# A change to a kernel

A Trainium2 kernel in Tile for eight cores. Each change is traced through the code before it is run; then its result is given, and at the end why.

## The inputs

From the reference program:

~~~python
kernel_name = 'mk_vit_tower_cls_d1_tok_img1024_r4_600986'
~~~

The reference program's inputs, by name, type and shape, before any split over the cores:

~~~text
x: bfloat16 [16, 512, 256, 4]
cls_tok: bfloat16 [1, 1, 256]
L0_tok_W0: bfloat16 [512, 256]
L0_tok_W1: bfloat16 [512, 256]
L0_tok_Wo: bfloat16 [256, 512]
L0_attn_w_q: bfloat16 [256, 256]
L0_attn_w_k: bfloat16 [256, 256]
L0_attn_w_v: bfloat16 [256, 256]
L0_attn_w_o: bfloat16 [256, 256]
L0_ffn_gate_w: bfloat16 [256, 8]
L0_ffn_gate_up_w: bfloat16 [8, 256, 1024]
L0_ffn_down_w: bfloat16 [8, 512, 256]
~~~

## The kernel

This version passes the check below.

~~~python
from contextlib import ExitStack
import concourse.bass as bass
import concourse.tile as tile
from concourse import mybir
from concourse.masks import make_identity
F32 = mybir.dt.float32
BF = mybir.dt.bfloat16
H16 = mybir.dt.float16
I32 = mybir.dt.int32
I16 = mybir.dt.int16
U32 = mybir.dt.uint32
ALU = mybir.AluOpType
ACTF = mybir.ActivationFunctionType
AX = mybir.AxisListType
NB = 15
PW = 130
NROW = 1026
RNDF = 12582912.0
RND16 = 1536.0
SAFE = 40.0
def input_shard_spec():
    return {"x": (("core_a", "core_b", "hbm"), None, None, None)}
def kernel(tc: tile.TileContext, ins: dict, outs: list) -> None:
    nc = tc.nc
    out = outs[0]
    x = ins["x"]
    V, S, G, T = nc.vector, nc.scalar, nc.gpsimd, nc.tensor
    st = ExitStack()
    with st:
        cp = st.enter_context(tc.sbuf_pool(name="const", bufs=1))
        bp = st.enter_context(tc.sbuf_pool(name="batch", bufs=2))
        wp = st.enter_context(tc.sbuf_pool(name="work", bufs=2))
        pss = st.enter_context(tc.psum_pool(name="pss", bufs=2))
        pso = st.enter_context(tc.psum_pool(name="pso", bufs=1))
        psa = st.enter_context(tc.psum_pool(name="psa", bufs=1))
        psm = st.enter_context(tc.psum_pool(name="psm", bufs=2))
        ist = ExitStack()
        ip = ist.enter_context(tc.sbuf_pool(name="init", bufs=1))
        def pm(shape, dt=F32):
            return psm.tile(shape, dt, name="pm")
        def pa(shape, dt=F32):
            return psa.tile(shape, dt, name="pa")
        def po_(shape, dt=F32):
            return pso.tile(shape, dt, name="po")
        def ps(shape, dt=F32):
            return pss.tile(shape, dt, name="sc")
        xbig = [ip.tile([128, 4, 256, 4], BF, name=f"xbig{b}") for b in range(2)]
        wraw = {}
        wall = ip.tile([128, 4, 2, 256], BF, name="wall")
        gw = cp.tile([128, 2, 8], BF, name="gw")
        clsr = cp.tile([2, 256], BF, name="clsr")
        def load(dst, src):
            nc.sync.dma_start(out=dst, in_=src)
        def load_x(h):
            load(xbig[0][:, 2 * h:2 * h + 2], x[0, h * 256:h * 256 + 256].rearrange("(t p) d e -> p t d e", p=128))
        def load_w(nm):
            wraw[nm] = ip.tile([128, 4, 256], BF, name=nm)
            load(wraw[nm][:], ins["L0_tok_" + nm][:, :].rearrange("(t p) d -> p t d", p=128))
        load_w("W0")
        load_x(0)
        load_w("W1")
        load_x(1)
        for i, nm in enumerate(("q", "k", "v")):
            load(wall[:, i], ins["L0_attn_w_" + nm][:, :].rearrange("(t p) d -> p t d", p=128))
        wraw["Wo"] = ip.tile([128, 2, 512], BF, name="Wo")
        load(wraw["Wo"][:], ins["L0_tok_Wo"][:, :].rearrange("(t p) e -> p t e", p=128))
        for k in range(2):
            load(clsr[k:k + 1], ins["cls_tok"][0])
        load(wall[:, 3], ins["L0_attn_w_o"][:, :].rearrange("(t p) d -> p t d", p=128))
        load(gw[:], ins["L0_ffn_gate_w"][:, :].rearrange("(t p) e -> p t e", p=128))
        load(xbig[1][:], x[1].rearrange("(t p) d e -> p t d e", p=128))
        gup = cp.tile([128, 8, 2, 1024], BF, name="gup")
        dwn = cp.tile([128, 8, 4, 256], BF, name="dwn")
        for e in range(0, 8, 2):
            load(gup[:, e:e + 2], ins["L0_ffn_gate_up_w"][e:e + 2].rearrange("e (t p) h -> p e t h", p=128))
            load(dwn[:, e:e + 2], ins["L0_ffn_down_w"][e:e + 2].rearrange("e (t p) d -> p e t d", p=128))
        idb = cp.tile([128, 128], BF, name="idb")
        make_identity(nc, idb[:])
        warm = cp.tile([1, 1], F32, name="warm")
        V.memset(warm[:], 0.0)
        S.activation(warm[:], warm[:], ACTF.Exp)
        idh = cp.tile([128, 128], H16, name="idh")
        V.tensor_copy(idh[:], idb[:])
        ones = cp.tile([128, 128], F32, name="ones")
        V.memset(ones[:], 1.0)
        onesq = cp.tile([128, 128], BF, name="onesq")
        V.memset(onesq[:], 1.0)
        mrnd = cp.tile([128, 1], F32, name="mrnd")
        V.memset(mrnd[:], -RND16)
        mhalf = cp.tile([128, 5], F32, name="mhalf")
        V.memset(mhalf[:], -0.5)
        hm4 = cp.tile([128, 4], F32, name="hm4")
        G.memset(hm4[:], 1.0)
        G.affine_select(out=hm4[:], in_=hm4[:], compare_op=ALU.is_ge, fill=0.0, base=0, pattern=[[-32, 4]], channel_multiplier=1)
        G.affine_select(out=hm4[:], in_=hm4[:], compare_op=ALU.is_ge, fill=0.0, base=31, pattern=[[32, 4]], channel_multiplier=-1)
        hsel = cp.tile([128, 4, 16], BF, name="hsel")
        G.memset(hsel[:], 0.0)
        for g in range(4):
            G.tensor_copy(hsel[:, g, 4 * g:4 * g + 4], hm4[:])
        mask16 = cp.tile([16, 16, 32], BF, name="mask16")
        G.memset(mask16[:], 1.0)
        G.affine_select(out=mask16[:], in_=mask16[:], compare_op=ALU.is_equal, fill=0.0, base=0, pattern=[[1, 16], [0, 32]],
                        channel_multiplier=-1)
        sel16 = cp.tile([16, 16, 32], BF, name="sel16")
        G.affine_select(out=sel16[:], in_=mask16[:], compare_op=ALU.is_equal, fill=0.0, base=-16, pattern=[[0, 16], [1, 32]],
                        channel_multiplier=0)
        wz = cp.tile([128, 512], BF, name="wz")
        V.memset(wz[:], 0.0)
        pw = pm([128, 512])
        for i in range(8):
            T.matmul(pw[:], wz[:, 0:128], wz[:], start=True, stop=True)
        Kmt = cp.tile([128, 2, 4, 512], BF, name="Km")
        V.memset(Kmt[:], 0.0)
        Km = [Kmt[:, 0], Kmt[:, 1]]
        def transpose_weight(src, nt, nk, name, eng, pm):
            dst = cp.tile([128, nk, nt * 128], BF, name=name)
            p = pm([128, nk, nt, 128], BF)
            for t_ in range(nt):
                for k in range(nk):
                    T.transpose(p[:, k, t_], src[:, t_, k * 128:(k + 1) * 128], idb[:])
            eng(dst[:].rearrange("p k e -> p (k e)"), p[:].rearrange("p k t e -> p (k t e)"))
            return dst
        W0T = transpose_weight(wraw["W0"], 4, 2, "W0T", V.tensor_copy, pa)
        W1T = transpose_weight(wraw["W1"], 4, 2, "W1T", V.tensor_copy, po_)
        def aff(eng, out_, in_, scale, bias=None):
            if eng is S:
                S.activation(out_, in_, ACTF.Identity, scale=scale, bias=0.0 if bias is None else bias)
            elif bias is None:
                eng.tensor_scalar(out_, in_, scale, None, ALU.mult)
            else:
                eng.tensor_scalar(out_, in_, scale, bias, ALU.mult, ALU.add)
        def copy(eng, out_, in_):
            (S.copy if eng is S else eng.tensor_copy)(out_, in_)
        def pow_rsqrt(dst, src, n):
            with tc.high_priority():
                G.tensor_tensor(dst, src, mhalf[:, 0:n], op=ALU.pow)
        def bcast_sum(wm, main, wc, cls, n):
            p = pm([128, n])
            T.matmul(p[:], wm, main, start=True, stop=False)
            T.matmul(p[:], wc, cls, start=False, stop=True)
            return p
        def quant_scales(mx, rmx, m, mean):
            a = wp.tile([128, 5], F32, name="qa")
            V.scalar_tensor_tensor(a[:], m, 127.0e5, rmx, op0=ALU.mult, op1=ALU.min)
            nb = wp.tile([128, 5], F32, name="qnb")
            V.tensor_tensor(nb[:], a[:], mean, op=ALU.mult)
            V.tensor_scalar(nb[:], nb[:], -1.0, RND16, ALU.mult, ALU.add)
            s = wp.tile([128, 5], F32, name="qs")
            V.tensor_tensor(s[:], mx, m, op=ALU.mult)
            V.tensor_scalar(s[:], s[:], 1e-5, 1.0 / 127.0, ALU.max, ALU.mult)
            return s, a, nb
        def recip127(mx):
            r = wp.tile([128, 5], F32, name="rmx")
            V.tensor_scalar(r[:], mx, 1e-30, 1.0 / 127.0, ALU.max, ALU.mult)
            V.reciprocal(r[:], r[:])
            return r
        def quantize(src, s, a, nb, eng):
            xq = wp.tile([128, 5, 256], BF, name="xq")
            for t_ in range(5):
                P = 128 if t_ < 4 else 1
                y = wp.tile([128, 256], H16, name="y", bufs=3)
                aff(eng[t_ % len(eng)], y[0:P], src[0:P, t_], a[0:P, t_:t_ + 1], nb[0:P, t_:t_ + 1])
                V.tensor_scalar(xq[0:P, t_], y[0:P], -RND16, s[0:P, t_:t_ + 1], ALU.add, ALU.mult)
            return xq
        def to_T(src, dst, engs):
            pc = pm([128, 2, 2], BF)
            for k in range(2):
                T.transpose(pc[:, k, 0:1], src[0:1, 4, k * 128:(k + 1) * 128], idb[0:1, 0:1])
            V.tensor_copy(dst[:, :, 512:513], pc[:, :, 0:1])
            for i, h in enumerate((0, 2)):
                p = pm([128, 2, 2, 128], BF)
                for t_ in range(2):
                    for k in range(2):
                        T.transpose(p[:, k, t_], src[:, h + t_, k * 128:(k + 1) * 128], idb[:])
                copy(engs[i], dst[:, :, h * 128:h * 128 + 256], p[:].rearrange("p k t e -> p k (t e)"))
        WT = {}
        def weight_means():
            asum = cp.tile([128, 4], F32, name="asum")
            for i in range(4):
                junk = ip.tile([128, 512], BF, name="junk", bufs=1)
                S.activation(junk[:], wall[:, i].rearrange("p t d -> p (t d)"), ACTF.Abs, accum_out=asum[:, i:i + 1])
            pas = pm([128, 4])
            T.matmul(pas[:], ones[:], asum[:], start=True, stop=True)
            wmean = cp.tile([128, 4], F32, name="wmean")
            V.tensor_scalar(wmean[:], pas[:], 1.0 / 65536.0, 1e-5, ALU.mult, ALU.max)
            wscale = cp.tile([128, 4], F32, name="wscale")
            V.reciprocal(wscale[:], wmean[:])
            cqk = cp.tile([128, 1], F32, name="cqk")
            V.tensor_scalar(cqk[:], wmean[:, 0:1], wmean[:, 1:2], 0.25, ALU.mult, ALU.mult)
            WT["mean"], WT["cqk"], WT["scale"] = wmean, cqk, wscale
            for nm in ("tq", "tk"):
                WT[nm] = cp.tile([128, 2, 16, 32], BF, name=nm)
                G.memset(WT[nm][:], 0.0)
            for nm in ("tv", "to"):
                WT[nm] = cp.tile([128, 2, 256], BF, name=nm)
        def ternary(i, eng):
            nm = ("tq", "tk", "tv", "to")[i]
            w1 = ip.tile([128, 512], F32, name="tw1")
            V.tensor_scalar(w1[:], wall[:, i].rearrange("p t d -> p (t d)"), WT["scale"][:, i:i + 1], 1.0, ALU.mult, ALU.min)
            w2 = ip.tile([128, 2, 256], H16, name="tw2", bufs=2)
            V.tensor_scalar(w2[:].rearrange("p t d -> p (t d)"), w1[:], -1.0, RND16, ALU.max, ALU.add)
            p = pm([128, 2, 2, 128], H16)
            for t_ in range(2):
                for k in range(2):
                    T.transpose(p[:, k, t_], w2[:, t_, k * 128:(k + 1) * 128], idh[:])
            if i < 2:
                dst, src = WT[nm][:, :, :, 0:16], p[:].rearrange("p k t (h r) -> p k (t h) r", r=16)
                for k in range(2):
                    shift(eng, dst[:, k], src[:, k])
            else:
                shift(eng, WT[nm][:].rearrange("p k e -> p (k e)"), p[:].rearrange("p k t e -> p (k t e)"))
        def shift(eng, dst, src):
            if eng is S:
                S.activation(dst, src, ACTF.Identity, bias=mrnd[:])
            else:
                V.tensor_scalar(dst, src, -RND16, None, ALU.add)
        B = [dict(), dict()]
        def front(b, pm):
            D = B[b]
            xT = ip.tile([128, 2, 512], BF, name="xT", bufs=2)
            for h in range(2):
                p = pm([128, 2, 2, 128], BF)
                for t_ in range(2):
                    for k in range(2):
                        T.transpose(p[:, k, t_], xbig[b][:, 2 * h + t_, k * 128:(k + 1) * 128, 0], idb[:])
                copy(V if b == 0 else S, xT[:, :, h * 256:h * 256 + 256], p[:].rearrange("p k t e -> p k (t e)"))
            D["xT"] = xT
        def phase1a(b):
            D = B[b]
            A_ = S if b == 0 else V
            xT = D["xT"]
            hid = ip.tile([128, 4, 512], BF, name="hid")
            for e in range(4):
                gu = ps([128, 2, 512]) if b == 0 else (po_([128, 512]), pa([128, 512]))
                gu = [gu[:, 0], gu[:, 1]] if b == 0 else [gu[0][:], gu[1][:]]
                for w_, W in enumerate((W0T, W1T)):
                    for k in range(2):
                        T.matmul(gu[w_], W[:, k, e * 128:(e + 1) * 128], xT[:, k], start=(k == 0), stop=(k == 1))
                gr = ip.tile([128, 512], BF, name="gr", bufs=2)
                S.activation(gr[:], gu[0], ACTF.Relu)
                V.tensor_tensor(hid[:, e], gu[1], gr[:], op=ALU.mult)
                yield 1.1
            H = D["H"]
            mv = bp.tile([128, 5, 2], F32, name="mv")
            mxn = bp.tile([128, 2, 5], F32, name="mxn")
            def rowstats(t0, t1):
                for t_ in range(t0, t1):
                    st6 = wp.tile([128, 6], F32, name="st6", bufs=3)
                    V.bn_stats(st6[:], H[:, t_])
                    V.bn_aggr(mv[:, t_], st6[:])
                V.tensor_reduce(mxn[:, 0, t0:t1], H[:, t0:t1], axis=AX.X, op=ALU.max)
                V.tensor_reduce(mxn[:, 1, t0:t1], H[:, t0:t1], axis=AX.X, op=ALU.min)
            rowstats(4, 5)
            yield 1.0
            for t2 in range(2):
                ph = (pm if b == 0 else (po_, pa)[t2])([128, 2, 256])
                for i in range(2):
                    t_ = t2 * 2 + i
                    for e in range(4):
                        T.matmul(ph[:, i], hid[:, e, t_ * 128:(t_ + 1) * 128], WT["o"][:, e], start=(e == 0), stop=(e == 3))
                copy(S, H[:, 2 * t2:2 * t2 + 2], ph[:])
                yield 1.0
                rowstats(2 * t2, 2 * t2 + 2)
                yield 2.2
            D["mv"], D["mxn"] = mv, mxn
        def phase1b(b):
            D = B[b]
            A_ = S if b == 0 else V
            H, mv, mxn = D["H"], D["mv"], D["mxn"]
            mean = mv[:, :, 0]
            ve = wp.tile([128, 5], F32, name="ve")
            V.tensor_scalar(ve[:], mv[:, :, 1], 1e-5, None, ALU.add)
            rstd = wp.tile([128, 5], F32, name="rstd")
            pow_rsqrt(rstd[:], ve[:], 5)
            vn = wp.tile([128, 5], F32, name="vn")
            V.reciprocal(vn[:], ve[:])
            V.tensor_tensor(vn[:], vn[:], mv[:, :, 1], op=ALU.mult)
            vs = wp.tile([128, 1], F32, name="vs")
            V.tensor_reduce(vs[:], vn[:, 0:4], axis=AX.X, op=ALU.add)
            mx = wp.tile([128, 5], F32, name="mx")
            V.tensor_tensor(mx[:], mxn[:, 0], mean, op=ALU.subtract)
            V.tensor_tensor(mxn[:, 1], mean, mxn[:, 1], op=ALU.subtract)
            V.tensor_tensor(mx[:], mx[:], mxn[:, 1], op=ALU.max)
            rmx = recip127(mx[:])
            yield 1.2
            pv = bcast_sum(ones[:], vs[:], ones[0:1], vn[0:1, 4:5], 1)
            rsb = wp.tile([128, 1], F32, name="rsb")
            V.tensor_scalar(rsb[:], pv[:], 1.0 / 513.0, 1e-5, ALU.mult, ALU.add)
            pow_rsqrt(rsb[:], rsb[:], 1)
            V.tensor_scalar(rstd[:], rstd[:], rsb[:], None, ALU.mult)
            s, a, nb = quant_scales(mx[:], rmx[:], rstd[:], mean)
            yield 2.0
            xq = quantize(H, s, a, nb, (S, V, S, V, V) if b == 0 else (V, V, S))
            yield 2.5
            xqT = bp.tile([128, 2, 513], BF, name="xqT")
            to_T(xq, xqT, (S, V) if b == 0 else (V, V))
            yield 1.5
            wmean, cqk = WT["mean"], WT["cqk"]
            QK = bp.tile([128, 2, 4, 513], BF, name="QK")
            Qt, Kt = QK[:, 0], QK[:, 1]
            pc = pm([128, 2, 4])
            for g in range(4):
                for w_, W in enumerate((WT["tq"], WT["tk"])):
                    for k in range(2):
                        T.matmul(pc[:, w_, g:g + 1], W[:, k, 4 * g:4 * g + 4].rearrange("p h r -> p (h r)"), xqT[:, k, 512:513],
                                 start=(k == 0), stop=(k == 1))
            V.tensor_scalar(Qt[:, :, 512], pc[:, 0], cqk[:], None, ALU.mult)
            V.tensor_copy(Kt[:, :, 512], pc[:, 1])
            yield 0.6
            for g in range(4):
                pp = ps([128, 2, 512]) if b == 0 else None
                pp = [pp[:, 0], pp[:, 1]] if b == 0 else [pm([128, 512])[:] for _ in range(2)]
                for w_, W in enumerate((WT["tq"], WT["tk"])):
                    for k in range(2):
                        T.matmul(pp[w_], W[:, k, 4 * g:4 * g + 4].rearrange("p h r -> p (h r)"), xqT[:, k, 0:512],
                                 start=(k == 0), stop=(k == 1))
                aff(V, Qt[:, g, 0:512], pp[0], cqk[:])
                copy(A_, Kt[:, g, 0:512], pp[1])
                yield 1.2
            sq = ip.tile([128, 4, 256, 4], BF, name="xbig0")[:].rearrange("p a b c -> p (a b c)").rearrange("p (w g c) -> p w g c", w=2, g=4)
            sqc = wp.tile([128, 2, 4], BF, name="sqc")
            for g in range(4):
                for w_ in range(2):
                    if b == 0 and w_ == 1:
                        S.activation(sq[:, w_, g], QK[:, w_, g, 0:512], ACTF.Square)
                    else:
                        V.tensor_tensor(sq[:, w_, g], QK[:, w_, g, 0:512], QK[:, w_, g, 0:512], op=ALU.mult)
            V.tensor_tensor(sqc[:], QK[:, :, :, 512], QK[:, :, :, 512], op=ALU.mult)
            n2 = wp.tile([16, 2], F32, name="n2")
            n2c = wp.tile([16, 2], F32, name="n2c")
            Vp = bp.tile([128, 4, 16, 32], BF, name="Vp")
            Vc = bp.tile([1, 16, 32], BF, name="Vc")
            G.memset(Vp[:, :, :, 17:32], 0.0)
            G.memset(Vc[:, :, 17:32], 0.0)
            G.memset(Vp[:, :, :, 16:17], 1.0)
            G.memset(Vc[:, :, 16:17], 1.0)
            for t2 in range(2):
                pp = pm([128, 2, 256])
                for i in range(2):
                    t_ = 2 * t2 + i
                    for k in range(2):
                        T.matmul(pp[:, i], xqT[:, k, t_ * 128:(t_ + 1) * 128], WT["tv"][:, k], start=(k == 0), stop=(k == 1))
                aff(A_, Vp[:, 2 * t2:2 * t2 + 2, :, 0:16], pp[:].rearrange("p i (h r) -> p i h r", r=16), wmean[:, 2:3])
                yield 0.8
            pq = pm([16, 2])
            for w_ in range(2):
                pn = pm([16, 512])
                for g in range(4):
                    T.matmul(pn[:], hsel[:, g], sq[:, w_, g], start=(g == 0), stop=(g == 3))
                    T.matmul(pq[:, w_:w_ + 1], hsel[:, g], sqc[:, w_, g:g + 1], start=(g == 0), stop=(g == 3))
                V.tensor_reduce(n2[:, w_:w_ + 1], pn[:], axis=AX.X, op=ALU.max)
            V.tensor_tensor(n2c[:], n2[:], pq[:], op=ALU.max)
            V.tensor_tensor(n2[:, 0:1], n2c[:, 0:1], n2c[:, 1:2], op=ALU.mult)
            V.tensor_scalar(n2[:, 0:1], n2[:, 0:1], SAFE * SAFE, None, ALU.is_gt)
            pb = pm([1, 1])
            T.matmul(pb[:], n2[:, 0:1], ones[0:16, 0:1], start=True, stop=True)
            flag = bp.tile([1, 1], I32, name="flag")
            V.tensor_scalar(flag[:], pb[:], 0.5, None, ALU.is_gt)
            yield 1.0
            pp = pm([1, 256])
            for k in range(2):
                T.matmul(pp[:], xqT[:, k, 512:513], WT["tv"][:, k], start=(k == 0), stop=(k == 1))
            aff(A_, Vc[:, :, 0:16], pp[:].rearrange("p (h r) -> p h r", r=16), wmean[0:1, 2:3])
            pp = pm([16, 512])
            T.matmul(pp[:], onesq[0:1, 0:16], Vc[:].rearrange("p h r -> p (h r)"), start=True, stop=True)
            vbd = bp.tile([16, 16, 32], BF, name="vbd")
            V.tensor_tensor(vbd[:].rearrange("p h r -> p (h r)"), pp[:], mask16[:].rearrange("p h r -> p (h r)"), op=ALU.mult)
            D.update(Qt=Qt, Kt=Kt, Vp=Vp, Vc=Vc, vbd=vbd, flag=flag)
            yield 1.0
        def guard(b):
            D = B[b]
            Qt, Kt = D["Qt"], D["Kt"]
            fl = nc.values_load(D["flag"][0:1, 0:1], min_val=0, max_val=1,
                                skip_runtime_bounds_check_because="a comparison result is 0 or 1")
            with tc.If(fl != 0):
                nm = wp.tile([128, 5, 16], BF, name="nm", bufs=1)
                with tc.For_i(0, 4) as g:
                    Kg = Kt[:, bass.ds(g, 1)].rearrange("p o c -> p (o c)")
                    for j in range(4):
                        qm = wp.tile([128, 513], BF, name="qm", bufs=1)
                        V.tensor_scalar(qm[:], Qt[:, bass.ds(g, 1)].rearrange("p o c -> p (o c)"), hm4[:, j:j + 1], None, ALU.mult)
                        for t_ in range(5):
                            P = 128 if t_ < 4 else 1
                            sc = pss.tile([128, 2, 512], F32, name="sc")
                            q = qm[:, t_ * 128:t_ * 128 + P]
                            T.matmul(sc[0:P, 0], q, Kg[:, 0:512], start=True, stop=True)
                            T.matmul(sc[0:P, 1, 0:1], q, Kg[:, 512:513], start=True, stop=True)
                            mm = wp.tile([128, 2], F32, name="mm")
                            V.tensor_reduce(mm[0:P, 0:1], sc[0:P, 0], axis=AX.X, op=ALU.max)
                            V.tensor_scalar(nm[0:P, t_, bass.ds(g * 4 + j, 1)], sc[0:P, 1, 0:1], mm[0:P, 0:1], -1.0, ALU.max, ALU.mult)
                nmT = wp.tile([16, 513], BF, name="nmT", bufs=1)
                for t_ in range(5):
                    P = 128 if t_ < 4 else 1
                    p = pm([16, 128], BF)
                    T.transpose(p[:, 0:P], nm[0:P, t_], idb[0:P, 0:P])
                    V.tensor_copy(nmT[:, t_ * 128:t_ * 128 + P], p[:, 0:P])
                for g in range(4):
                    sl = sel16[:, 4 * g:4 * g + 4].rearrange("p h r -> p (h r)")
                    for c0, n in ((0, 512), (512, 1)):
                        p = pm([128, 512])
                        T.matmul(p[:, 0:n], sl, nmT[:, c0:c0 + n], start=True, stop=True)
                        V.tensor_tensor(Qt[:, g, c0:c0 + n], Qt[:, g, c0:c0 + n], p[:, 0:n], op=ALU.add)
                    p = pm([128, 1])
                    T.matmul(p[:], sl, onesq[0:16, 0:1], start=True, stop=True)
                    one = wp.tile([128, 1], F32, name="one")
                    V.tensor_copy(one[:], p[:])
                    V.tensor_scalar(Kt[:, g], Kt[:, g], one[:], None, ALU.add)
        def attention(b):
            D = B[b]
            Qt, Kt, Vp, Vc, vbd, O = (D[n] for n in ("Qt", "Kt", "Vp", "Vc", "vbd", "O"))
            kbd = bp.tile([128, 4, 16], BF, name="kbd")
            qbd = bp.tile([128, 4, 4], BF, name="qbd")
            G.memset(kbd[:], 0.0)
            kq32 = wp.tile([128, 2, 4], F32, name="kq32")
            G.tensor_copy(kq32[:, 0], Kt[:, :, 512])
            G.tensor_copy(kq32[:, 1], Qt[:, :, 512])
            for g in range(4):
                G.tensor_scalar(kbd[:, g, 4 * g:4 * g + 4], hm4[:], kq32[:, 0, g:g + 1], None, ALU.mult)
                G.tensor_scalar(qbd[:, g], hm4[:], kq32[:, 1, g:g + 1], None, ALU.mult)
            eck = bp.tile([16, 512], BF, name="eck")
            mmx = D["mmx"] = bp.tile([128, 2, 5, 4], F32, name="mmx")
            st6 = D["st6"] = bp.tile([128, 5, 4, 6], F32, name="ost6")
            def cls_key():
                pck = pa([16, 512])
                for g in range(4):
                    T.matmul(pck[:], kbd[:, g], Qt[:, g, 0:512], start=(g == 0), stop=(g == 3))
                S.activation(eck[:], pck[:], ACTF.Exp)
            last = [None]
            def mask_keys(g):
                for j in range(4):
                    r = slice(32 * j, 32 * j + 32)
                    (V if g == 0 else G).tensor_copy(Km[g % 2][r, j], Kt[r, g, 0:512])
            def scores(u):
                g, kb, jj = u // 8, u // 2 % 4, u % 2
                sc = pss.tile([128, 2, 512], F32, name="sc")
                for i in range(2):
                    j = 2 * jj + i
                    last[0] = T.matmul(sc[:, i], Km[g % 2][:, j, kb * 128:(kb + 1) * 128], Qt[:, g, 0:512], start=True, stop=True)
                return sc
            def values(po, u, E, after):
                g, kb, jj = u // 8, u // 2 % 4, u % 2
                for i in range(2):
                    j = 2 * jj + i
                    mm = T.matmul(po[32 * j:32 * j + 32, :], Vp[:, kb, 4 * g + j], E[:, i], start=(kb == 0), stop=False, skip_group_check=True)
                    if after is not None:
                        queue_behind(mm, after)
            def evac(po, g):
                T.matmul(po[:], vbd[:, 4 * g:4 * g + 4].rearrange("p h r -> p (h r)"), eck[:], start=False, stop=True, skip_group_check=True)
                OT = wp.tile([128, 512], BF, name="OT")
                V.tensor_copy(OT[:], po[:])
                return OT
            def norm(OT, g):
                pt = pa([128, 4, 4, 32], BF)
                for t_ in range(4):
                    T.transpose(pt[:, t_].rearrange("p j r -> p (j r)"), OT[:, t_ * 128:(t_ + 1) * 128], idb[:])
                rc4 = wp.tile([128, 4, 4], F32, name="rc4")
                V.reciprocal(rc4[:], pt[:, :, :, 16])
                V.tensor_tensor(O[:, 0:4, 4 * g:4 * g + 4], pt[:, :, :, 0:16], rc4[:].unsqueeze(3).broadcast_to([128, 4, 4, 16]), op=ALU.mult)
                Og = O[:].rearrange("p t h r -> p t (h r)")[:, :, 64 * g:64 * g + 64]
                for t_ in range(4):
                    V.bn_stats(st6[:, t_, g], Og[:, t_])
                V.tensor_reduce(mmx[:, 0, 0:4, g], Og[:, 0:4], axis=AX.X, op=ALU.max)
                V.tensor_reduce(mmx[:, 1, 0:4, g], Og[:, 0:4], axis=AX.X, op=ALU.min)
            def cls_query():
                pcq = pa([128, 4, 16])
                for kb in range(4):
                    for g2 in range(4):
                        T.matmul(pcq[:, kb, 4 * g2:4 * g2 + 4], Kt[:, g2, kb * 128:(kb + 1) * 128], qbd[:, g2], start=True, stop=True)
                pcc = pa([1, 16])
                for g2 in range(4):
                    T.matmul(pcc[:, 4 * g2:4 * g2 + 4], Kt[:, g2, 512:513], qbd[:, g2], start=True, stop=True)
                ecq = wp.tile([128, 4, 16], BF, name="ecq")
                S.activation(ecq[:], pcq[:], ACTF.Exp)
                ecc = wp.tile([1, 16], BF, name="ecc")
                S.activation(ecc[:], pcc[:], ACTF.Exp)
                yield
                pcv = pa([16, 512])
                for kb in range(4):
                    T.matmul(pcv[:], ecq[:, kb], Vp[:, kb].rearrange("p h r -> p (h r)"), start=(kb == 0), stop=False)
                T.matmul(pcv[:], ecc[:], Vc[:].rearrange("p h r -> p (h r)"), start=False, stop=True)
                cvm = wp.tile([16, 512], BF, name="cvm", bufs=1)
                V.tensor_tensor(cvm[:], pcv[:], mask16[:].rearrange("p h r -> p (h r)"), op=ALU.mult)
                yield
                pco = pa([1, 16, 32])
                T.matmul(pco[:].rearrange("p h r -> p (h r)"), onesq[0:16, 0:1], cvm[:], start=True, stop=True)
                rc = wp.tile([1, 16], F32, name="rc")
                V.reciprocal(rc[:], pco[:, :, 16])
                V.tensor_tensor(O[0:1, 4], pco[:, :, 0:16], rc[:].unsqueeze(2).broadcast_to([1, 16, 16]), op=ALU.mult)
                yield
                Oc = O[:, 4].rearrange("p h r -> p (h r)")
                for g in range(4):
                    V.bn_stats(st6[:, 4, g], Oc[:, 64 * g:64 * g + 64])
                V.tensor_reduce(mmx[:, 0, 4], Oc.rearrange("p (g r) -> p g r", g=4), axis=AX.X, op=ALU.max)
                V.tensor_reduce(mmx[:, 1, 4], Oc.rearrange("p (g r) -> p g r", g=4), axis=AX.X, op=ALU.min)
                yield
            cq = cls_query()
            mask_keys(0)
            mask_keys(1)
            sc = [scores(0), scores(1)]
            po, OT = None, None
            for u in range(0, 32, 2):
                g = u // 8
                Es = []
                for i in range(2):
                    E = wp.tile([128, 2, 512], BF, name="E", bufs=4)
                    S.activation(E[:], sc.pop(0)[:], ACTF.Exp)
                    Es.append(E)
                    after = None
                    if u + i + 2 < 32:
                        sc.append(scores(u + i + 2))
                        after = last[0]
                if u == 2:
                    cls_key()
                if u % 8 == 0:
                    po = pso.tile([128, 512], F32, name="po")
                for i in range(2):
                    values(po, u + i, Es[i], after)
                if u % 8 == 6:
                    OT = evac(po, g)
                    if g < 2:
                        mask_keys(g + 2)
                if u >= 8 and u % 8 == 0:
                    norm(OT, g - 1)
                if u in (2, 4, 6, 10):
                    next(cq)
                yield 1.9
            norm(OT, 3)
        def post(b, help_):
            D = B[b]
            wmean = WT["mean"]
            O = D["O"][:].rearrange("p t h r -> p t (h r)")
            mmx, st6 = D["mmx"], D["st6"]
            A_ = help_
            ag = wp.tile([128, 2, 2], F32, name="ag")
            V.bn_aggr(ag[:, 0], st6[:, 0:4].rearrange("p t g s -> p (t g) s"))
            V.bn_aggr(ag[:, 1], st6[:, 4])
            V.tensor_tensor(mv2 := wp.tile([128, 2], F32, name="agm")[:], ag[:, :, 0], ag[:, :, 0], op=ALU.mult)
            V.tensor_tensor(ag[:, :, 1], ag[:, :, 1], mv2, op=ALU.add)
            mxn = wp.tile([128, 2, 5], F32, name="mxn")
            V.tensor_reduce(mxn[:, 0], mmx[:, 0], axis=AX.X, op=ALU.max)
            V.tensor_reduce(mxn[:, 1], mmx[:, 1], axis=AX.X, op=ALU.min)
            yield 0.8
            pv = bcast_sum(w4[:], ag[:, 0], w1c[0:1], ag[0:1, 1], 2)
            mom = wp.tile([128, 2], F32, name="mom")
            V.tensor_copy(mom[:], pv[:])
            rsb = wp.tile([128, 1], F32, name="rsb")
            V.tensor_tensor(rsb[:], mom[:, 0:1], mom[:, 0:1], op=ALU.mult)
            V.scalar_tensor_tensor(rsb[:], mom[:, 1:2], 1e-5, rsb[:], op0=ALU.add, op1=ALU.subtract)
            pow_rsqrt(rsb[:], rsb[:], 1)
            mx = wp.tile([128, 5], F32, name="mx")
            V.tensor_scalar(mx[:], mxn[:, 0], mom[:, 0:1], None, ALU.subtract)
            V.tensor_scalar(mxn[:, 1], mxn[:, 1], mom[:, 0:1], None, ALU.subtract)
            V.scalar_tensor_tensor(mx[:], mxn[:, 1], -1.0, mx[:], op0=ALU.mult, op1=ALU.max)
            rmx = recip127(mx[:])
            s, a, nb = quant_scales(mx[:], rmx[:], rsb[:].broadcast_to([128, 5]), mom[:, 0:1].broadcast_to([128, 5]))
            yield 2.2
            xq = quantize(O, s, a, nb, (A_, V))
            yield 2.2
            xoT = bp.tile([128, 2, 513], BF, name="xqT")
            to_T(xq, xoT, (A_, V))
            yield 1.2
            H = D["H"]
            mv = wp.tile([128, 5, 2], F32, name="mv")
            ve = wp.tile([128, 5], F32, name="ve")
            rstd = wp.tile([128, 5], F32, name="rstd")
            def rowstats(t_):
                st = wp.tile([128, 6], F32, name="st6", bufs=3)
                V.bn_stats(st[:], H[:, t_])
                V.bn_aggr(mv[:, t_], st[:])
            pp = pm([2, 256])
            for k in range(2):
                T.matmul(pp[:], xoT[:, k, 512:513].broadcast_to([128, 2]), WT["to"][:, k], start=(k == 0), stop=(k == 1))
            V.scalar_tensor_tensor(H[0:2, 4], pp[:], wmean[0:2, 3:4], H[0:2, 4], op0=ALU.mult, op1=ALU.add)
            for t2 in range(2):
                pp = pm([128, 2, 256])
                for i in range(2):
                    t_ = 2 * t2 + i
                    for k in range(2):
                        T.matmul(pp[:, i], xoT[:, k, t_ * 128:(t_ + 1) * 128], WT["to"][:, k], start=(k == 0), stop=(k == 1))
                V.scalar_tensor_tensor(H[:, 2 * t2:2 * t2 + 2], pp[:], wmean[:, 3:4], H[:, 2 * t2:2 * t2 + 2], op0=ALU.mult, op1=ALU.add)
                for i in range(2):
                    rowstats(2 * t2 + i)
                if t2 == 0:
                    rowstats(4)
                V.tensor_scalar(ve[:, 2 * t2:2 * t2 + 2], mv[:, 2 * t2:2 * t2 + 2, 1], 1e-5, None, ALU.add)
                pow_rsqrt(rstd[:, 2 * t2:2 * t2 + 2], ve[:, 2 * t2:2 * t2 + 2], 2)
                yield 1.8
            V.tensor_scalar(ve[:, 4:5], mv[:, 4:5, 1], 1e-5, None, ALU.add)
            pow_rsqrt(rstd[:, 4:5], ve[:, 4:5], 1)
            xp = D["xp"][:].bitcast(BF)
            for t_ in range(5):
                P = 128 if t_ < 4 else 2
                V.tensor_scalar(xp[0:P, t_, 0, 0:256], H[0:P, t_], mv[0:P, t_, 0:1], rstd[0:P, t_:t_ + 1], ALU.subtract, ALU.mult)
            yield 1.6
            x2T = bp.tile([128, 2, 513], BF, name="xqT")
            to_T(xp[:, :, 0, 0:256], x2T, (A_, V))
            for t_ in range(4):
                G.tensor_copy(xp[:, t_, 1, 0:256], xp[:, t_, 0, 0:256])
            yield 1.2
            pr = pm([128, 5, 8])
            for t_ in range(5):
                for k in range(2):
                    lhs = x2T[:, k, t_ * 128:(t_ + 1) * 128] if t_ < 4 else x2T[:, k, 512:513].broadcast_to([128, 128])
                    T.matmul(pr[:, t_], lhs, gw[:, k], start=(k == 0), stop=(k == 1))
            lg = wp.tile([128, 5, 8], F32, name="lg")
            V.tensor_copy(lg[:], pr[:])
            m8 = wp.tile([128, 5, 8], F32, name="m8")
            ix = wp.tile([128, 5, 8], U32, name="ix")
            for t_ in range(5):
                V.max(m8[:, t_], lg[:, t_])
                V.max_index(ix[:, t_], m8[:, t_], lg[:, t_])
            ixf = wp.tile([128, 2, 5], F32, name="ixf")
            V.tensor_copy(ixf[:], ix[:, :, 0:2].rearrange("p t k -> p k t"))
            oh = wp.tile([128, 2, 5, 8], F32, name="oh")
            V.tensor_tensor(oh[:], iota8[:].unsqueeze(1).unsqueeze(1).broadcast_to([128, 2, 5, 8]),
                            ixf[:].unsqueeze(3).broadcast_to([128, 2, 5, 8]), op=ALU.is_equal)
            m = wp.tile([128, 5, 8], BF, name="m")
            V.tensor_tensor(m[:], oh[:, 0], oh[:, 1], op=ALU.add)
            yield 2.0
            rk = pm([128, 5, 8])
            for t_ in range(4):
                T.matmul(rk[:, t_ + 1:5], onesq[:], m[:, t_:t_ + 1].broadcast_to([128, 4 - t_, 8]), start=(t_ == 0), stop=False,
                         skip_group_check=True)
            T.matmul(rk[:, 0:4], tri[:], m[:, 0:4], start=False, stop=True, skip_group_check=True)
            wk = wp.tile([128, 2, 5], F32, name="wk")
            V.tensor_tensor(wk[:, 1], m8[:, :, 1], m8[:, :, 0], op=ALU.subtract)
            S.activation(wk[:, 1], wk[:, 1], ACTF.Exp)
            ne = wp.tile([128, 8], F32, name="ne")
            V.tensor_tensor(ne[:], rk[:, 4], m[:, 4], op=ALU.add)
            V.tensor_scalar(ne[:], ne[:], 63.5, 1.0 / 128.0, ALU.add, ALU.mult)
            V.tensor_scalar(ne[:], ne[:], RNDF, None, ALU.add)
            V.tensor_scalar(ne[:], ne[:], -RNDF, None, ALU.add)
            inc = wp.tile([128, 8], F32, name="inc")
            V.tensor_tensor_scan(inc[:], ones[:, 0:8], ne[:], 0.0, op0=ALU.mult, op1=ALU.add)
            base = wp.tile([128, 8], F32, name="base")
            V.tensor_tensor(base[:], inc[:], ne[:], op=ALU.subtract)
            sb = wp.tile([128, 5, 8], F32, name="sb")
            V.scalar_tensor_tensor(sb[:], base[:].unsqueeze(1).broadcast_to([128, 5, 8]), 128.0, rk[:], op0=ALU.mult, op1=ALU.add)
            V.tensor_tensor(oh[:], oh[:], sb[:].unsqueeze(1).broadcast_to([128, 2, 5, 8]), op=ALU.mult)
            slot = wp.tile([128, 2, 5], F32, name="slot")
            V.tensor_reduce(slot[:], oh[:], axis=AX.X, op=ALU.add)
            sloti = wp.tile([128, 2, 5], I32, name="sloti")
            V.tensor_copy(sloti[:], slot[:])
            V.tensor_scalar(wk[:, 0], wk[:, 1], 1.0, 2.0, ALU.add, ALU.mult)
            V.reciprocal(wk[:, 0], wk[:, 0])
            V.tensor_tensor(wk[:, 1], wk[:, 1], wk[:, 0], op=ALU.mult)
            V.tensor_copy(D["xp"][:, 0:4, :, 129], wk[:, :, 0:4].rearrange("p k t -> p t k"))
            seen = []
            for t_ in range(4):
                for k in range(2):
                    scatter(xs_d[b], sloti[:, k, t_:t_ + 1], D["xp"][:, t_, k], seen)
            yield 3.0
            slc = wp.tile([2, 2, 2], F32, name="slc")
            V.tensor_tensor(slc[:, 0], slot[0:2, :, 4], id2[:], op=ALU.mult)
            V.tensor_tensor(slc[:, 1], wk[0:2, :, 4], id2[:], op=ALU.mult)
            slr = wp.tile([2, 2], F32, name="slr")
            V.tensor_reduce(slr[:], slc[:], axis=AX.X, op=ALU.add)
            slci = wp.tile([2, 1], I32, name="slci")
            V.tensor_copy(slci[:], slr[:, 0:1])
            V.tensor_copy(D["xp"][0:2, 4, 0, 129:130], slr[:, 1:2])
            scatter(xs_d[b], slci[:], D["xp"][0:2, 4, 0], seen)
            cmp = wp.tile([1, NB, 8], F32, name="cmp")
            V.tensor_tensor(cmp[:], inc[0:1].unsqueeze(1).broadcast_to([1, NB, 8]), iotaj[:].unsqueeze(2).broadcast_to([1, NB, 8]), op=ALU.is_le)
            ej = wp.tile([1, NB], F32, name="ej")
            V.tensor_reduce(ej[:], cmp[:], axis=AX.X, op=ALU.add)
            eji = bp.tile([1, NB], I32, name="eji")
            V.tensor_scalar(eji[:], ej[:], 7.0, None, ALU.min)
            D["eji"] = eji
            yield 8.0
        def queue_behind(later, earlier):
            tc.add_manual_dep(later.ins, earlier.ins.name, mybir.DependencyInfo(mybir.DependencyClass.NoSync, mybir.DependencyReason.DATA),
                              reason="four column tiles of the array side by side")
        def scatter(dst, idx, src, seen):
            i_ = G.indirect_dma_start(out=dst[:, :], out_offset=bass.IndirectOffsetOnAxis(ap=idx, axis=0), in_=src, in_offset=None)
            for o_ in seen:
                tc.declare_no_dep(i_.ins, o_.ins, reason="rows of two scatters are distinct")
            seen.append(i_)
        def experts(b):
            D = B[b]
            eji = D["eji"]
            xsc = []
            for j0 in range(0, NB, 5):
                c_ = lp.tile([128, 5, PW], F32, name="xsb", bufs=4)
                nc.sync.dma_start(out=c_[:], in_=xs_d[b][j0 * 128:(j0 + 5) * 128].rearrange("(j p) c -> p j c", p=128))
                xsc += [c_[:, i] for i in range(5)]
            seen = []
            def tr(j):
                pt = po_([128, 2, 128], BF)
                for k in range(2):
                    T.transpose(pt[:, k], xsc[j].bitcast(BF)[:, k * 128:(k + 1) * 128], idb[:])
                xj = lp.tile([128, 2, 128], BF, name="xj", bufs=3)
                V.tensor_copy(xj[:], pt[:])
                return xj
            def gate_up(j, xj):
                er = nc.values_load(eji[0:1, j:j + 1], engines=[mybir.EngineType.PE], min_val=0, max_val=7,
                                    skip_runtime_bounds_check_because="the value is clamped to 0..7 above")
                gu = pss.tile([128, 2, 512], F32, name="sc")
                for w_ in range(2):
                    for f in range(4):
                        for k in range(2):
                            c0 = w_ * 512 + f * 128
                            T.matmul(gu[:, w_, f * 128:(f + 1) * 128], gup[:, bass.ds(er, 1), k, c0:c0 + 128].rearrange("p o c -> p (o c)"),
                                     xj[:, k], start=(k == 0), stop=(k == 1))
                th = lp.tile([128, 512], H16, name="th")
                S.activation(th[:], gu[:, 0], ACTF.Tanh, scale=0.5)
                gp = lp.tile([128, 512], BF, name="gp")
                V.scalar_tensor_tensor(gp[:], th[:], 1.0, gu[:, 0], op0=ALU.add, op1=ALU.mult)
                up = lp.tile([128, 512], BF, name="up")
                S.copy(up[:], gu[:, 1])
                hm = lp.tile([128, 4, 128], BF, name="hm", bufs=3)
                V.tensor_tensor(hm[:].rearrange("p f n -> p (f n)"), gp[:], up[:], op=ALU.mult)
                return er, hm
            def down(j, er, hm):
                pd = pa([128, 256])
                for f in range(4):
                    T.matmul(pd[:], hm[:, f], dwn[:, bass.ds(er, 1), f].rearrange("p o d -> p (o d)"), start=(f == 0), stop=(f == 3))
                ys = lp.tile([128, 256], BF, name="ys", bufs=2)
                aff(S, ys[:], pd[:], xsc[j][:, 129:130])
                scatter(yb_d[b], xsc[j].bitcast(I32)[:, 128:129], ys[:], seen)
            xj = {0: tr(0), 1: tr(1)}
            g_ = {}
            yield 1.0
            for j in range(NB + 2):
                if j < NB:
                    g_[j] = gate_up(j, xj.pop(j))
                if j + 2 < NB:
                    xj[j + 2] = tr(j + 2)
                if j >= 2:
                    down(j - 2, *g_.pop(j - 2))
                yield 1.7
        def finish(b):
            D = B[b]
            H = D["H"]
            ylc = lp.tile([1, 2, 256], BF, name="ylc", bufs=1)
            nc.sync.dma_start(out=ylc[:], in_=yb_d[b][1024:1026].rearrange("(o k) d -> o k d", o=1))
            yl = []
            for h in range(2):
                y_ = lp.tile([128, 2, 2, 256], BF, name="yl", bufs=2)
                nc.sync.dma_start(out=y_[:], in_=yb_d[b][h * 512:h * 512 + 512].rearrange("(t p k) d -> p t k d", p=128, k=2))
                yl.append(y_)
            yield 3.0
            minec = ylc[:, 0]
            V.tensor_tensor(H[0:1, 4], H[0:1, 4], ylc[:, 0], op=ALU.add)
            V.tensor_tensor(minec, H[0:1, 4], ylc[:, 1], op=ALU.add)
            everyc = lp.tile([1, 8, 256], BF, name="everyc", bufs=1)
            mine, every = [], []
            for h in range(2):
                m_ = lp.tile([128, 512], BF, name="mine", bufs=2)
                Hh = H[:, 2 * h:2 * h + 2]
                for k in range(2):
                    V.tensor_tensor(Hh if k == 0 else m_[:].rearrange("p (t d) -> p t d", d=256), Hh, yl[h][:, :, k], op=ALU.add)
                mine.append(m_)
                every.append(lp.tile([128, 8, 512], BF, name="every", bufs=1)[:] if h == 0 else Kmt[:].rearrange("p a b c -> p (a b) c"))
            yield 3.0
            with tc.collective(replica_groups=[list(range(8))], shared_outs=[every[0], every[1], everyc[:]], sems=2) as cc:
                n = [cc.remote_dma_broadcast_einops(every[h], mine[h][:], remote_sem=cc.sems[h], repeat="R p f -> S p R f") for h in range(1)]
                n1 = cc.remote_dma_broadcast_einops(every[1], mine[1][:], remote_sem=cc.sems[1], repeat="R p f -> S p R f")
                n1 += cc.remote_dma_broadcast_einops(everyc[:], minec, remote_sem=cc.sems[1], repeat="R p f -> S p R f")
                cc.wait_inc(cc.sems[0], n[0], acquire=[every[0]])
                cc.wait_inc(cc.sems[1], n1, acquire=[every[1], everyc[:]])
            for h in range(2):
                for r in range(8):
                    nc.sync.dma_start(out=out[2 * r + b, 1 + 256 * h:257 + 256 * h].rearrange("(t p) d -> p t d", p=128),
                                      in_=every[h][:, r].rearrange("p (t d) -> p t d", d=256))
            nc.sync.dma_start(out=out.rearrange("(r b) s d -> b s r d", b=2)[b, 0:1], in_=everyc[:])
            yield 6.0
        def run(*streams):
            live = [[s, g] for s, g in ((x_ if isinstance(x_, tuple) else (0.0, x_)) for x_ in streams)]
            while live:
                c_ = min(live, key=lambda l_: l_[0])
                try:
                    c_[0] += next(c_[1])
                except StopIteration:
                    live.remove(c_)
        def chain(*gens):
            for g_ in gens:
                yield from g_
        for b in range(2):
            Ht = bp.tile([128, 5, 256], F32, name="H")
            G.memset(Ht[:, 4], 0.0)
            G.tensor_copy(Ht[0:2, 4], clsr[:])
            Ot = bp.tile([128, 5, 16, 16], F32, name="O")
            G.memset(Ot[:, 4], 0.0)
            B[b].update(H=Ht, O=Ot)
        front(0, pm)
        weight_means()
        WT["o"] = transpose_weight(wraw["Wo"], 2, 4, "WoT", V.tensor_copy, pa)
        run(phase1a(0))
        for i in range(3):
            ternary(i, V)
        run(phase1b(0))
        front(1, pa)
        run(phase1a(1))
        ternary(3, V)
        iota8 = cp.tile([128, 8], F32, name="iota8")
        iota8i = cp.tile([128, 8], I32, name="iota8i")
        G.iota(iota8i[:], pattern=[[1, 8]], base=0, channel_multiplier=0)
        G.tensor_copy(iota8[:], iota8i[:])
        iotaj = cp.tile([1, NB], F32, name="iotaj")
        iotaji = cp.tile([1, NB], I32, name="iotaji")
        G.iota(iotaji[:], pattern=[[1, NB]], base=0, channel_multiplier=0)
        G.tensor_copy(iotaj[:], iotaji[:])
        tri = cp.tile([128, 128], BF, name="tri")
        G.affine_select(out=tri[:], in_=onesq[:], compare_op=ALU.is_gt, fill=0.0, base=0, pattern=[[1, 128]], channel_multiplier=-1)
        id2 = cp.tile([2, 2], F32, name="id2")
        G.tensor_copy(id2[:], idb[0:2, 0:2])
        w4 = cp.tile([128, 128], F32, name="w4")
        G.memset(w4[:], 4.0 / 513.0)
        w1c = cp.tile([1, 128], F32, name="w1c")
        G.memset(w1c[:], 1.0 / 513.0)
        zs = ip.tile([128, 4, 256, 4], BF, name="xbig0")[:].rearrange("p a b c -> p (a b c)").bitcast(F32)[:, 0:NB * PW].rearrange("p (j c) -> p j c", c=PW)
        G.memset(zs, 0.0)
        G.iota(zs.bitcast(I32)[:, :, 128:129], pattern=[[128, NB], [0, 1]], base=NROW, channel_multiplier=1)
        xs_d = [nc.dram_tensor(f"xs{b}", [NB * 128, PW], F32) for b in range(2)]
        yb_d = [nc.dram_tensor(f"yb{b}", [NROW + NB * 128, 256], BF) for b in range(2)]
        for b in range(2):
            nc.sync.dma_start(out=xs_d[b].rearrange("(j p) c -> p j c", p=128), in_=zs)
            xp = cp.tile([128, 5, 2, PW], F32, name=f"xp{b}")
            for k in range(2):
                G.iota(xp[:].bitcast(I32)[:, 0:4, k, 128:129], pattern=[[256, 4], [0, 1]], base=k, channel_multiplier=2)
            G.iota(xp[:].bitcast(I32)[0:2, 4, 0, 128:129], pattern=[[0, 1]], base=1024, channel_multiplier=1)
            B[b].update(xp=xp)
        guard(0)
        run(phase1b(1))
        run(attention(0))
        ist.close()
        lp = st.enter_context(tc.sbuf_pool(name="late", bufs=2, reuse_waits="tile"))
        guard(1)
        run(post(0, V))
        run(attention(1))
        run(post(1, S))
        run(experts(0))
        with tc.manual_schedule(engines={mybir.EngineType.PE, mybir.EngineType.Activation, mybir.EngineType.DVE}):
            run(experts(1), (6.0, finish(0)))
        run(finish(1))
~~~

## The check

Each version is built for the chip and then run in the instruction-level simulator with its race detector on. The run must end, and the outputs must be finite and agree with the reference within bounds. A version can fail by a data race, a semaphore race, a deadlock, NaN or inf, wrong values, a read of memory that it has not written, or a refusal by the build. The simulator fills memory that was never written with NaN and refuses most reads of bytes that still belong to an earlier tile. Tile gives a tile its slot at its first write; tiles of one tag take their slots in the order in which the code first writes them, while other ready work may be reordered; a deadlock over slots is found when the kernel is built. The race detector takes semaphore waits and drains, with what follows from them, as order. Queue order serves between TensorE's matmuls and transposes, except in the row-tile case below; on another engine it does not order a compute instruction's write after an earlier compute instruction's read, whatever the distance. It also counts as data races, when nothing orders them, two engines on one PSUM bank and 32-partition quadrant, reads included; two matmuls from different row tiles of one tiling mode into one bank and quadrant; and two Pool instructions in which different Q7 cores both read or both write the same 16 partitions, the cores being counted from each operand's start partition. A wait on an engine's compute instruction covers its earlier compute instructions. Most reads of SBUF or PSUM bytes last written under another tensor's name are refused, padding included.

## Change 1, to the kernel above

~~~diff
--- before.py
+++ after.py
@@ -679,54 +679,60 @@
             D = B[b]
             eji = D["eji"]
             xsc = []
-            for j0 in range(0, NB, 5):
-                c_ = lp.tile([128, 5, PW], F32, name="xsb", bufs=4)
-                nc.sync.dma_start(out=c_[:], in_=xs_d[b][j0 * 128:(j0 + 5) * 128].rearrange("(j p) c -> p j c", p=128))
-                xsc += [c_[:, i] for i in range(5)]
+            for j0 in range(0, NB, 3):
+                c_ = lp.tile([128, 3, PW], F32, name="xsb", bufs=5)
+                nc.sync.dma_start(out=c_[:], in_=xs_d[b][j0 * 128:(j0 + 3) * 128].rearrange("(j p) c -> p j c", p=128))
+                xsc += [c_[:, i] for i in range(3)]
             seen = []
-            def tr(j):
-                pt = po_([128, 2, 128], BF)
-                for k in range(2):
-                    T.transpose(pt[:, k], xsc[j].bitcast(BF)[:, k * 128:(k + 1) * 128], idb[:])
-                xj = lp.tile([128, 2, 128], BF, name="xj", bufs=3)
-                V.tensor_copy(xj[:], pt[:])
-                return xj
+            def transposes(jx, jh, hm):
+                pt = po_([128, 6, 128], BF)
+                xj = hT = None
+                if jx < NB:
+                    for k in range(2):
+                        T.transpose(pt[:, k], xsc[jx].bitcast(BF)[:, k * 128:(k + 1) * 128], idb[:])
+                    xj = lp.tile([128, 2, 128], BF, name="xj", bufs=3)
+                    V.tensor_copy(xj[:], pt[:, 0:2])
+                if hm is not None:
+                    for f in range(4):
+                        T.transpose(pt[:, 2 + f], hm[:, f * 128:(f + 1) * 128], idb[:])
+                    hT = lp.tile([128, 4, 128], BF, name="hT")
+                    S.copy(hT[:], pt[:, 2:6])
+                return xj, hT
             def gate_up(j, xj):
                 er = nc.values_load(eji[0:1, j:j + 1], engines=[mybir.EngineType.PE], min_val=0, max_val=7,
                                     skip_runtime_bounds_check_because="the value is clamped to 0..7 above")
                 gu = pss.tile([128, 2, 512], F32, name="sc")
                 for w_ in range(2):
-                    for f in range(4):
-                        for k in range(2):
-                            c0 = w_ * 512 + f * 128
-                            T.matmul(gu[:, w_, f * 128:(f + 1) * 128], gup[:, bass.ds(er, 1), k, c0:c0 + 128].rearrange("p o c -> p (o c)"),
-                                     xj[:, k], start=(k == 0), stop=(k == 1))
+                    for k in range(2):
+                        T.matmul(gu[:, w_], xj[:, k], gup[:, bass.ds(er, 1), k, w_ * 512:w_ * 512 + 512].rearrange("p o c -> p (o c)"),
+                                 start=(k == 0), stop=(k == 1))
                 th = lp.tile([128, 512], H16, name="th")
                 S.activation(th[:], gu[:, 0], ACTF.Tanh, scale=0.5)
                 gp = lp.tile([128, 512], BF, name="gp")
                 V.scalar_tensor_tensor(gp[:], th[:], 1.0, gu[:, 0], op0=ALU.add, op1=ALU.mult)
                 up = lp.tile([128, 512], BF, name="up")
                 S.copy(up[:], gu[:, 1])
-                hm = lp.tile([128, 4, 128], BF, name="hm", bufs=3)
-                V.tensor_tensor(hm[:].rearrange("p f n -> p (f n)"), gp[:], up[:], op=ALU.mult)
+                hm = lp.tile([128, 512], BF, name="hm", bufs=3)
+                V.tensor_tensor(hm[:], gp[:], up[:], op=ALU.mult)
                 return er, hm
-            def down(j, er, hm):
+            def down(j, er, hT):
                 pd = pa([128, 256])
                 for f in range(4):
-                    T.matmul(pd[:], hm[:, f], dwn[:, bass.ds(er, 1), f].rearrange("p o d -> p (o d)"), start=(f == 0), stop=(f == 3))
+                    T.matmul(pd[:], hT[:, f], dwn[:, bass.ds(er, 1), f].rearrange("p o d -> p (o d)"), start=(f == 0), stop=(f == 3))
                 ys = lp.tile([128, 256], BF, name="ys", bufs=2)
-                aff(S, ys[:], pd[:], xsc[j][:, 129:130])
+                aff(V, ys[:], pd[:], xsc[j][:, 129:130])
                 scatter(yb_d[b], xsc[j].bitcast(I32)[:, 128:129], ys[:], seen)
-            xj = {0: tr(0), 1: tr(1)}
-            g_ = {}
+            xj = {0: transposes(0, 0, None)[0], 1: transposes(1, 0, None)[0]}
+            g_, h_ = {}, {}
             yield 1.0
-            for j in range(NB + 2):
+            for j in range(NB + 3):
                 if j < NB:
                     g_[j] = gate_up(j, xj.pop(j))
-                if j + 2 < NB:
-                    xj[j + 2] = tr(j + 2)
-                if j >= 2:
-                    down(j - 2, *g_.pop(j - 2))
+                jh = j - 2 if 0 <= j - 2 < NB else None
+                if jh is not None or j + 2 < NB:
+                    xj[j + 2], h_[j - 2] = transposes(j + 2, jh, None if jh is None else g_[jh][1])
+                if j >= 3:
+                    down(j - 3, g_.pop(j - 3)[0], h_.pop(j - 3))
                 yield 1.7
         def finish(b):
             D = B[b]
~~~

### Trace

1. The diff, hunk by hunk.
 - xsb loads: chunks of 3 row blocks instead of 5, `bufs=5` instead of 4. This touches tag "xsb", the reads of `xs_d[b]` and the list `xsc`.
 - `tr` becomes `transposes(jx, jh, hm)`: PSUM tag "po", now [128, 6, 128] BF; tag "xj"; new tag "hT", default 2 slots; a new ScalarE copy out of PSUM.
 - `gate_up`: the operands swap roles. `xj` is stationary, `gup` moves 512 columns, and `hm` becomes [128, 512].
 - `down`: takes `hT`; `ys` moves from S to V.
 - Driver loop: `NB + 3` trips, dicts `g_` and `h_`, and `down` lags by 3.

2. Chunk loads. `range(0, 15, 3)` gives j0 = 0, 3, 6, 9, 12, each loading rows j0*128 to (j0+3)*128, so the last ends at 1920 = NB*128. `xsc` gets 5*3 = 15 entries, and entry 14 is `c_[:, 2]` of chunk 4. Every row of `xs_d` is first written from `zs`, so nothing unwritten is read.
 Do five slots suffice? Batch 0 fills all five. Batch 1's chunk 0 then needs the release of batch 0's chunk 0, whose last readers are `down(0..2)` and their scatters. All of these are earlier in the code than `experts(1)` and wait on nothing in it. Closed by `run(experts(0))` standing before the manual block.

3. Space. A chunk is 3*130*4 = 1560 bytes, 1568 padded, so five take 7840. Formerly 2600 bytes, 2624 padded, times 4 was 10496. `hT` adds 2*1024 = 2048; `hm` stays 3*1024. The net is 608 bytes less. In PSUM, `pt` is 6*128*2 = 1536 bytes, inside one 2 KiB bank, and tag "po" already holds a full-bank tile. No growth.

4. `gate_up` arithmetic. `T.matmul(gu[:, w_], xj[:, k], gup[...])` has stationary [128 d, 128 tokens] and moving [128 d, 512], so the output is [128 tokens, 512] fp32 = 2048 bytes, exactly one bank per `w_`. Start is set on k = 0 and stop on k = 1, and each `w_` has its own bank, so neither group's start clears the other's bits.
 Is a register-held offset legal on the moving side? `dwn[:, bass.ds(er, 1), f]` was already a moving operand with one, and the new slice has the same form. Columns `w_*512` to `w_*512+512` cover 0..1023: gate first, then up, as before. The elementwise chain uses [128, 512] throughout.

5. Transposing back. `hm[:, f*128:(f+1)*128]` is [tokens, features of block f]; its transpose is [features, tokens], which is what the old `hm[:, f]` held. `down` contracts it with `dwn[..., f]`, whose partition is the feature within block f. The result is again [tokens, 256], and the intermediate is copied as bf16 without change.
 The Trainium skill's PSUM page warns that a 2-byte transpose writes in pairs within 4-byte words. Each output here is 128 unit-step elements starting at (2+f)*256 bytes, so every pair is an aligned word. Input, identity and output are all BF. Transposes clear bits in the bank, but nothing in `pt` accumulates.

6. The bank of `pt` is shared by PE, V and S. Order in code: two transposes into blocks 0..1, `V.tensor_copy(xj[:], pt[:, 0:2])`, four transposes into blocks 2..5, `S.copy(hT[:], pt[:, 2:6])`. Could PE write block 2 while V reads block 0? The PSUM page counts that as a collision even at disjoint columns. Both accesses are to one PSUM tile, and Tile's bank tracking serialises any same-bank pair of two engines within a tensor. So the third transpose waits for V's copy, S waits for the transposes, and V and S are ordered through them. The next `pt` has the single "po" slot and waits for both readers. No bank race.

7. Trips by hand.
 - Before the loop: `transposes(0, 0, None)` and `(1, 0, None)` fill xj 0 and 1.
 - j = 0: gate_up(0); jh None, j+2 = 2 < 15; xj[2] set, h_[-2] = None.
 - j = 1: gate_up(1), xj[3], h_[-1] = None.
 - j = 2: gate_up(2), xj[4], h_[0] from `g_[0][1]`; no down.
 - j = 3: gate_up(3), xj[5], h_[1]; down(0) pops g_[0] and h_[0].
 - j = 8: gate_up(8), xj[10], h_[6], down(5).
 - j = 13: gate_up(13); jx = 15 skips the first branch; h_[11]; xj[15] = None, never popped.
 - j = 16: no gate_up, h_[14] from g_[14]; down(13).
 - j = 17: jh would be 15, so None, and 19 is not below 15, so no call; down(14).
 All 15 scatters are issued. At j = 13..16 only blocks 2..5 are written and only `pt[:, 2:6]` is read, so old bytes of the bank are never read.

8. Slot lifetimes.
 - "hm", 3 slots: hm[j] takes the slot of hm[j-3], whose transposes stood in trip j-1. Enough.
 - "hT", 2 slots: h_[j-2] takes the slot of h_[j-4], read by down(j-4) in trip j-1. Enough, though it is created before down(j-3).
 - "xj", 3 slots: xj[j+2] takes that of xj[j-1], read in trip j-1.
 - "ys", 2 slots: waits for the scatter two before. `pd` and `pt` have one slot each, freed by readers earlier in code.
 Every slot wait points to earlier code.

9. Could the manual order in `experts(1)` close a cycle? PE: gate_up(j), x transposes, hm transposes, down(j-3). V: gp[j], hm[j], xj copy, ys[j-3]. S: th[j], up[j], hT copy. PE's hm transposes wait for V's xj copy, which sits behind hm[j]; that needs S's up[j], which needs gate_up(j), already issued on PE. S's hT copy waits for PE and precedes only the next trip. ys waits for down(j-3), and the next down waits for ys. Each edge goes forward. `finish(0)`'s V additions wait on batch 0's scatters, which depend only on `experts(0)`. No cycle.

10. `aff(V, ys[:], pd[:], xsc[j][:, 129:130])` takes the `tensor_scalar` branch with bias None. Its one tensor input is PSUM, its scalar is an SBUF [P, 1] fp32 column, and its output is a bf16 SBUF tile; all are legal. Padding rows still have scale 0. The S copy reads bf16 from PSUM, which ScalarE may do at element-aligned addresses.

11. `er` now stays live for three further trips, so four PE register values overlap instead of three. The register budget is not printed, and the Trainium skill does not say; one more is a small demand.

12. Weighing: no fault was found. The riskiest new access is the mix of PE writes with V and S reads in one bank of `pt`, closed by the same-tensor bank dependency and the code order of `V.tensor_copy(xj[:], pt[:, 0:2])` before the hm transposes. Small residual risk lies in register allocation. The forecast is that the version passes.

Verdict before the run: it passes the check (chance of passing: 90 in 100).

### Result

The version passed the check.

## Why change 1 passed

A near version deadlocked:

~~~text
concourse.bass_interp.DeadlockException: Deadlock detected!
Tile hm_3171 (needed by I-3172, InstTensorTensor from kernel.py::716) is waiting for a slot of tag 'hm' (without tag= or offset=, a tile's tag is its name) of pool 'late' (bufs=2); all of that tag's slots are held by hm_3129, hm_3150.
If the tiles on a line above must be live at the same time, raise bufs= for their tag or give some of them another tag.
Core 0, ins I-3177, InstTensorCopy from kernel.py::694 deadlocked waiting for instruction I-3172, InstTensorTensor from kernel.py::716 to start in instruction I-3177
[cut]
~~~

From that version to this one:

~~~diff
--- before.py
+++ after.py
@@ -681,5 +681,5 @@
             xsc = []
             for j0 in range(0, NB, 3):
-                c_ = lp.tile([128, 3, PW], F32, name="xsb", bufs=6)
+                c_ = lp.tile([128, 3, PW], F32, name="xsb", bufs=5)
                 nc.sync.dma_start(out=c_[:], in_=xs_d[b][j0 * 128:(j0 + 3) * 128].rearrange("(j p) c -> p j c", p=128))
                 xsc += [c_[:, i] for i in range(3)]
@@ -713,5 +713,5 @@
                 up = lp.tile([128, 512], BF, name="up")
                 S.copy(up[:], gu[:, 1])
-                hm = lp.tile([128, 512], BF, name="hm")
+                hm = lp.tile([128, 512], BF, name="hm", bufs=3)
                 V.tensor_tensor(hm[:], gp[:], up[:], op=ALU.mult)
                 return er, hm
~~~

The place most likely to break is the slot count of tag "hm". In trip j the driver first runs `gate_up(j, xj.pop(j))`, whose `V.tensor_tensor(hm[:], gp[:], up[:], op=ALU.mult)` is the first write of hm[j]. Only afterwards does `transposes(j + 2, jh, ...)` read hm[j-2], with jh = j - 2. So in `experts(1)`, where `manual_schedule` keeps VectorE's written order and the `xj` copy behind hm[j], hm[j-2], hm[j-1] and hm[j] must be live together: three slots.

`hm = lp.tile([128, 512], BF, name="hm", bufs=3)` supplies them. hm[j] then reuses the slot of hm[j-3], whose transposes stand in trip j-1, earlier in the code.

The near version leaves out `bufs=3`, so the tag gets the pool's default of 2. Its message says so: hm_3171 waits for a slot of 'hm' (bufs=2), both held by hm_3129 and hm_3150, likely hm[j-2] and hm[j-1]. I-3177, an InstTensorCopy from line 694, is by the diffs' line numbers the `xj` copy; it stands after hm[j] on VectorE and waits for I-3172 to start. The transposes that would free hm[j-2] come after the x transposes in the same single-slot `po` bank, so they need that copy, and the cycle closes.

The rule, a tile takes its slot at its first write, comes from the stated check; that both slots were still held comes from the message. The other difference, xsb 6 to 5, is not named in the message.

On a chip. No chip run of this version is shown, and a pass in the simulator leaves that open.

The trace in hindsight. The forecast was right. Step 8 decided it: "hm[j] takes the slot of hm[j-3], whose transposes stood in trip j-1. Enough." Recounted, three tiles are live and three slots exist; the near run shows that two deadlock.

Step 9 is true and leaves the slot waits to step 8: its PE, V and S edges recount correctly, and at two slots the wait of hm[j] for the transposes of hm[j-2] closes a cycle with the chain it lists, hm transposes behind the xj copy behind hm[j]. Steps 2, 3 and 7 recount: 15 entries, 608 bytes less, 15 scatters.

Step 11 rested on a register budget that is not printed; the pass settles that doubt for the build.

To carry over. When a consumer is moved to a later trip of a software-pipelined loop, count, in code order and across trips, the tiles of its tag first written from the one it reads up to that consumer, and check that `bufs=` covers them all, both ends included.
